# A change to a kernel

A Trainium2 kernel in raw Bass. Each change is traced through the code before it is run; then its result is given, and at the end why.

## The inputs

From the reference program:

~~~python
kernel_name = 'mk_hybrid_d1_jaxref_r8_364c13'
~~~

The reference program's inputs, by name, type and shape:

~~~text
L0_attn_a_x: float32 [4, 512, 512]
L0_attn_a_w1: float32 [512, 512]
L0_attn_a_w2: float32 [512, 512]
L0_attn_a_b2: float32 [512]
L0_attn_a_sparse_mask: float32 [512, 512]
L0_attn_b_Wqkv: float32 [512, 384]
L0_attn_b_bqkv: float32 [384]
L0_attn_b_Wo: float32 [128, 512]
L0_attn_b_bo: float32 [512]
L0_ffn_weight: float32 [512, 512]
L0_ffn_bias: float32 [512]
L0_ffn_centroids: float32 [64, 512]
L0_ffn_assignments: int32 [512]
~~~

## The kernel

This version passes the check below.

~~~python
from contextlib import ExitStack
import concourse.bass as bass
from concourse import mybir
F32 = mybir.dt.float32
F32R = mybir.dt.float32r
I32 = mybir.dt.int32
ALU = mybir.AluOpType
ACT = mybir.ActivationFunctionType
AX = mybir.AxisListType
P = 128
NB, S, D = 4, 512, 512
TPB = S // P
NT = NB * TPB
KC = D // P
DH = D // 4
NC = 64
EPS = 1e-5
THRESHOLD = 0.01
INV_TEMPERATURE = 10.0
SCALE = float(DH) ** -0.5
T_BANKS = 4
M_BANKS = 4
FREED_BY_VECTOR = ("attn", "q", "k", "pv", "wo")
def schedule():
    o = []
    dense = []
    def step(*s):
        kind, what, b, t = s
        lag = 6 if dense and dense[0][0] == "dn2" and len(dense) > 2 else 1
        if kind == "M" and len(dense) > lag:
            o.append(("bias_f",) + dense.pop(0))
        while kind in ("blend", "masked") and any(d[1:] == (b, t) for d in dense):
            o.append(("bias_f",) + dense.pop(0))
        o.append(s)
        if kind == "M" and what in ("dn2", "dn4"):
            dense.append(s[1:])
    def transposed(what, b, t):
        step("T", what, b, t)
        step("lo", what, b, t)
    def residual(what, stage, b, t):
        step(what, "", b, t)
        step("stats", stage, b, t)
    for c in range(KC):
        step("T", "w2", 0, c)
        step("w1", "", 0, c)
        step("lo", "w2", 0, c)
    for c in range(KC - 1):
        step("M", "attn", 0, c)
    step("stats", 1, 0, 0)
    step("stats", 1, 0, 1)
    step("biases", "", 0, 0)
    step("stats", 1, 0, 2)
    step("norm", 1, 0, 0)
    step("stats", 1, 0, 3)
    step("norm", 1, 0, 1)
    step("T", "x1", 0, 0)
    step("T", "x1", 0, 1)
    step("norm", 1, 0, 2)
    step("lo", "x1", 0, 0)
    step("lo", "x1", 0, 1)
    step("norm", 1, 0, 3)
    step("M", "attn", 0, KC - 1)
    step("mask_attn", "", 0, 0)
    for t in range(1, TPB):
        step("mask_attn", "", 0, t)
        step("split_attn", "", 0, t - 1)
    step("split_attn", "", 0, TPB - 1)
    step("T", "x1", 0, 2)
    step("T", "x1", 0, 3)
    for t in range(2, TPB):
        step("lo", "x1", 0, t)
    step("onehot", "", 0, 0)
    for t in range(TPB):
        step("T", "ffn", 0, t)
        if t:
            step("norm", 1, 1, t - 1)
        if t >= 2:
            step("T", "x1", 1, t - 2)
        step("M", "y1", 0, t)
        if t:
            residual("x1", 2, 0, t - 1)
        step("lo", "ffn", 0, t)
        if t >= 2:
            step("lo", "x1", 1, t - 2)
        step("stats", 1, 1, t)
        if t >= 2:
            step("norm", 2, 0, t - 2)
    transposed("cen", 0, 0)
    for b in range(1, NB):
        for t in range(TPB):
            jobs = []
            if b == 1 and t < 2:
                jobs.append(("x1", 1, t + 2))
            if b == 1 or t + 1 < TPB:
                jobs.append(("x2", b - 1, t + (b > 1)))
            for job in jobs:
                step("T", *job)
            if b == 1 and t == 0:
                step("norm", 1, 1, TPB - 1)
            step("M", "y1", b, t)
            if t:
                residual("x1", 2, b, t - 1)
            elif b == 1:
                residual("x1", 2, 0, TPB - 1)
            for job in jobs:
                step("lo", *job)
            if b == 1 and t == 0:
                step("norm", 2, 0, TPB - 2)
            elif b == 1 and t == 1:
                step("norm", 2, 0, TPB - 1)
            elif t >= 2:
                step("norm", 2, b, t - 2)
            if b + 1 < NB:
                step("stats", 1, b + 1, t)
                if t:
                    step("norm", 1, b + 1, t - 1)
        step("M", "cl2", b - 1, 0)
        residual("x1", 2, b, TPB - 1)
        step("norm", 2, b, TPB - 2)
        if b + 1 < NB:
            step("norm", 1, b + 1, TPB - 1)
            for t in range(TPB):
                step("T", "x1", b + 1, t)
                if t == TPB - 1:
                    step("T", "x2", b, 0)
                step("M", "dn2", b - 1, t)
                if t == 0:
                    step("norm", 2, b, TPB - 1)
                step("lo", "x1", b + 1, t)
                if t == TPB - 1:
                    step("lo", "x2", b, 0)
                if t == 0:
                    step("T", "tc2", b - 1, 0)
                    step("logit2", "", b - 1, 0)
                if t == 2:
                    step("prob2", "", b - 1, 0)
    b = NB - 1
    step("T", "x2", b, 0)
    step("T", "x2", b, 1)
    step("norm", 2, b, TPB - 1)
    step("lo", "x2", b, 0)
    step("M", "dn2", b - 1, 0)
    step("lo", "x2", b, 1)
    step("T", "tc2", b - 1, 0)
    step("T", "x2", b, 2)
    step("T", "x2", b, 3)
    step("logit2", "", b - 1, 0)
    step("lo", "x2", b, 2)
    step("lo", "x2", b, 3)
    step("M", "dn2", b - 1, 1)
    for t in range(TPB):
        step("blend", 2, 0, t)
    step("prob2", "", b - 1, 0)
    last_batch_clusters(step, 2)
    residual("x2", 3, 0, 0)
    residual("x2", 3, 0, 1)
    step("norm", 3, 0, 0)
    residual("x2", 3, 0, 2)
    step("norm", 3, 0, 1)
    step("M", "dn2", b, TPB - 1)
    step("T", "x3", 0, 0)
    residual("x2", 3, 0, 3)
    step("norm", 3, 0, 2)
    step("T", "x3", 0, 1)
    step("lo", "x3", 0, 0)
    step("norm", 3, 0, 3)
    step("lo", "x3", 0, 1)
    step("T", "x3", 0, 2)
    step("rows", "", 0, 0)
    step("early", "q", 0, 0)
    step("early", "k", 0, 0)
    step("T", "x3", 0, 3)
    step("lo", "x3", 0, 2)
    step("early", "v", 0, 0)
    step("lo", "x3", 0, 3)
    blends = [("blend", 4, *divmod(n, TPB)) for n in range(NT - TPB)]
    for b in range(NB):
        step("M", "q", b, 0)
        if b:
            residual("x3", 4, b - 1, TPB - 1)
            step("norm", 4, b - 1, TPB - 2)
            transposed("x4", b - 1, 0)
        step("M", "k", b, 0)
        step("lo_q", "", b, 0)
        if b:
            step("norm", 4, b - 1, TPB - 1)
            transposed("x4", b - 1, 1)
        step("M", "v", b, 0)
        step("lo_k", "", b, 0)
        if b + 1 < NB:
            for t in range(TPB):
                step("bias_o", "", b, t)
                step("masked", "x2", b + 1, t)
            while b == 0 and dense:
                o.append(("bias_f",) + dense.pop(0))
        else:
            for t in range(TPB):
                step("bias_o", "", b, t)
        if b:
            transposed("x4", b - 1, 2)
            transposed("x4", b - 1, 3)
        for t in range(TPB):
            step("M", "sc", b, t)
            if t == 0:
                step("T", "v", b, 0)
            step("exp", "", b, t)
            if t == 0:
                step("lo", "v", b, 0)
        fill = [("dn4", b - 1, t) for t in range(TPB - 1)] if b else [("dn2", NB - 2, 2), ("dn2", NB - 2, 3)]
        if b == NB - 1:
            fill = fill[:2]
        if b:
            step("M", "cl4", b - 1, 0)
        if b + 1 < NB:
            residual("x2", 3, b + 1, 0)
        if b >= 2:
            for blend in blends[(b - 2) * TPB:(b - 2) * TPB + 2]:
                step(*blend)
        step("T", "p", b, 0)
        if len(fill) > 1:
            step("M", *fill.pop(0))
        step("lo", "p", b, 0)
        if b >= 2:
            for blend in blends[(b - 2) * TPB + 2:(b - 1) * TPB]:
                step(*blend)
        if b and b < NB - 1:
            step("T", "tc4", b - 1, 0)
            step("logit4", "", b - 1, 0)
        if b + 1 < NB:
            residual("x2", 3, b + 1, 1)
        step("T", "p", b, 1)
        if b + 1 < NB:
            step("norm", 3, b + 1, 0)
        if len(fill) > 1:
            step("M", *fill.pop(0))
        step("lo", "p", b, 1)
        step("T", "p", b, 2)
        step("T", "p", b, 3)
        step("lo", "p", b, 2)
        step("lo", "p", b, 3)
        if b + 1 < NB:
            step("norm", 3, b + 1, 1)
            residual("x2", 3, b + 1, 2)
            residual("x2", 3, b + 1, TPB - 1)
        else:
            step("T", "tc4", b - 1, 0)
            step("logit4", "", b - 1, 0)
            step("prob4", "", b - 1, 0)
        step("M" if b < NB - 1 else "early", *fill.pop(0))
        if b + 1 < NB:
            step("T", "x3", b + 1, 0)
            step("norm", 3, b + 1, 2)
            step("lo", "x3", b + 1, 0)
        step("M", "pv", b, 0)
        if b + 1 < NB:
            step("T", "x3", b + 1, 1)
            step("T", "x3", b + 1, 2)
            step("norm", 3, b + 1, TPB - 1)
            if b:
                step("M", "dn4", b - 1, TPB - 1)
        else:
            step("M", "dn4", b - 1, 1)
        step("lo_o", "", b, 0)
        if b + 1 < NB:
            step("lo", "x3", b + 1, 1)
            step("lo", "x3", b + 1, 2)
        if b and b < NB - 1:
            step("T", "x3", b + 1, TPB - 1)
            step("prob4", "", b - 1, 0)
        for t in range(TPB):
            step("M", "wo", b, t)
            if b == 0 and t == 0:
                step("T", "x3", b + 1, TPB - 1)
        if b + 1 < NB:
            step("lo", "x3", b + 1, TPB - 1)
        for t in range(TPB - 1):
            residual("x3", 4, b, t)
            if t:
                step("norm", 4, b, t - 1)
    b = NB - 1
    step("M", "dn4", b - 1, 2)
    step("T", "x4", b, 0)
    residual("x3", 4, b, TPB - 1)
    step("norm", 4, b, TPB - 2)
    step("T", "x4", b, 1)
    step("lo", "x4", b, 0)
    step("norm", 4, b, TPB - 1)
    step("lo", "x4", b, 1)
    step("M", "dn4", b - 1, 3)
    step("T", "x4", b, 2)
    step("T", "x4", b, 3)
    for blend in blends[2 * TPB:2 * TPB + 1]:
        step(*blend)
    step("lo", "x4", b, 2)
    step("lo", "x4", b, 3)
    for blend in blends[2 * TPB + 1:2 * TPB + 3]:
        step(*blend)
    last_batch_clusters(step, 4)
    step("M", "dn4", b, TPB - 1)
    step("blend", 4, b, 0)
    for n in range(NT):
        if n in (NT - 6, NT - 4, NT - 2):
            step("blend", 4, b, (n - NT + 8) // 2)
        step("out", "", *divmod(n, TPB))
    return o
def last_batch_clusters(step, stage):
    b, dense = NB - 1, f"dn{stage}"
    if stage == 4:
        step("early", "cl4", b, 0)
    step("M", f"cl{stage}", b, 0)
    step("T", f"tc{stage}", b, 0)
    step(f"logit{stage}", "", b, 0)
    if stage == 4:
        step("blend", 4, b - 1, TPB - 1)
    step("M", dense, b, 0)
    step("M", dense, b, 1)
    step(f"prob{stage}", "", b, 0)
    step(f"best{stage}", "", 0, 0)
    step(f"mask{stage}", "", 0, 0)
    step("M", dense, b, 2)
def program(nc, x_d, w1_d, w2_d, b2_d, sparse_d, wqkv_d, bqkv_d, wo_d, bo_d, ffn_d, fb_d, cen_d,
            assign_d, out_d):
    STEPS = schedule()
    T_AT = {}
    M_AT = {}
    for s in STEPS:
        if s[0] == "T":
            T_AT[s[1:]] = len(T_AT)
        if s[0] in ("best2", "best4"):
            T_AT[s[0], 0, 0] = len(T_AT)
        if s[0] in ("mask2", "mask4"):
            M_AT[s[0], 0, 0] = len(M_AT)
        if s[0] == "M":
            M_AT[s[1:]] = len(M_AT)
    M_JOBS = list(M_AT)
    STAT_AT = {s[1:]: n for n, s in enumerate([s for s in STEPS if s[0] == "stats"])}
    MASK_AT = {s[1:]: n for n, s in enumerate([s for s in STEPS if s[0] == "masked"])}
    BIAS_F_AT = {s[1:]: n for n, s in enumerate([s for s in STEPS if s[0] == "bias_f"])}
    BLEND_AT = {s[1:]: n for n, s in enumerate([s for s in STEPS if s[0] == "blend"])}
    BIAS_AT = {s[2:]: n for n, s in enumerate([s for s in STEPS if s[0] == "bias_o"])}
    NORM_AT = {s[1:]: n for n, s in enumerate([s for s in STEPS if s[0] == "norm"])}
    HI_JOBS = [j for j in T_AT if j[0] not in ("tc2", "tc4", "best2", "best4")]
    HI_AT = {j: n for n, j in enumerate(HI_JOBS)}
    SOFT = [(s[0][-1], s[2]) for s in STEPS if s[0] in ("logit2", "logit4")]
    assert list(T_AT.values()) == [T_AT[j] for j in [
        (s[1:] if s[0] == "lo" else ("tc" + s[0][-1], s[2], 0) if s[0] in ("logit2", "logit4") else (s[0], 0, 0))
        for s in STEPS if s[0] in ("lo", "logit2", "logit4", "best2", "best4")]]
    ctx = ExitStack()
    with ctx:
        def sb(name, shape, dt=F32):
            return ctx.enter_context(nc.sbuf_tensor(name, shape, dt))
        def sem(name):
            return ctx.enter_context(nc.semaphore(name))
        x_tok = sb("x_tok", [P, NT, D])
        y_tok = sb("y_tok", [P, NT, D])
        odd_hi = sb("odd_hi", [P, KC, S], F32R)
        odd_lo = sb("odd_lo", [P, KC, S], F32R)
        even_hi = sb("even_hi", [P, KC, S], F32R)
        even_lo = sb("even_lo", [P, KC, S], F32R)
        xn_odd = sb("xn_odd", [P, TPB, D])
        xn_even = sb("xn_even", [P, TPB, D])
        w2_raw = sb("w2_raw", [P, KC, D])
        w1_raw = y_tok[:, KC:2 * KC, :]
        ffn_raw = w2_raw
        w1_hi, w1_lo = even_hi, even_lo
        w2t_hi = sb("w2t_hi", [P, KC, D], F32R)
        w2t_lo = sb("w2t_lo", [P, KC, D], F32R)
        pt_hi, pt_lo = w2t_hi, w2t_lo
        sparse = y_tok[:, NT - 2 * KC:NT - KC, :]
        attn_f = y_tok[:, NT - KC:NT, :]
        attn_hi = sb("attn_hi", [P, KC, D], F32R)
        attn_lo = sb("attn_lo", [P, KC, D], F32R)
        ffn_hi = sb("ffn_hi", [P, KC, D], F32R)
        ffn_lo = sb("ffn_lo", [P, KC, D], F32R)
        cen_hl = sb("cen_hl", [P, KC, 2 * NC], F32R)
        wqkv_raw = y_tok[:, 2 * KC:3 * KC, 0:3 * DH]
        wo_raw = y_tok[:, NT - 3, :]
        wqkv_hi = sb("wqkv_hi", [P, KC, 3 * DH], F32R)
        wqkv_lo = sb("wqkv_lo", [P, KC, 3 * DH], F32R)
        wo_hi = sb("wo_hi", [P, D], F32R)
        wo_lo = sb("wo_lo", [P, D], F32R)
        p_tok = w2_raw
        gelu = y_tok[:, NT - 2:NT, :]
        q_hi = attn_hi[:, 0, :]
        q_lo = attn_hi[:, 1, :]
        k_hi = attn_hi[:, 2, :]
        k_lo = attn_hi[:, 3, :]
        v_hi = attn_lo[:, 0, :]
        v_lo = attn_lo[:, 1, :]
        o_hi = attn_lo[:, 2, :]
        o_lo = attn_lo[:, 3, :]
        vt = sb("vt", [P, S])
        lg = sb("lg", [P, S])
        cen_raw = lg[0:NC, :]
        cl = sb("cl", [P, TPB, NC])
        ce = sb("ce", [P, TPB, NC])
        best = sb("best", [P, TPB, NC])
        best1 = sb("best1", [P, NC])
        onehot = sb("onehot", [P, D], F32R)
        assign = y_tok[:, 2, :].bitcast(I32)
        cluster = sb("cluster", [P, 1])
        csel = sb("csel", [P, P], F32R)
        csel1 = sb("csel1", [NC, 1])
        rows = sb("rows", [P, D])
        ident = sb("ident", [P, P])
        ones = sb("ones", [P, P], F32R)
        bias1 = sb("bias1", [P, D], F32R)
        bias_f = sb("bias_f", [P, D])
        bias_raw = y_tok[0:33, 0, :]
        bqkv = sb("bqkv", [P, 3])
        bo = sb("bo", [P, D])
        half = sb("half", [P, 1])
        st = sb("st", [P, 2, 6])
        mv = sb("mv", [P, 4 * NT, 2])
        ve = sb("ve", [P, 4 * NT])
        rstd = sb("rstd", [P, 4 * NT])
        nbias = sb("nbias", [P, 4 * NT])
        mx = sb("mx", [P, NT])
        nmx = sb("nmx", [P, NT])
        den = sb("den", [P, NT])
        rden = sb("rden", [P, NT])
        cmx = sb("cmx", [P, TPB])
        csum = sb("csum", [P, TPB])
        crec = sb("crec", [P, TPB])
        qsel = sb("qsel", [P, 2, NT])
        t_bank = [ctx.enter_context(nc.psum_tensor(f"t_bank{i}", [P, 512], F32)) for i in range(T_BANKS)]
        m_bank = [ctx.enter_context(nc.psum_tensor(f"m_bank{i}", [P, 512], F32)) for i in range(M_BANKS)]
        ld = {k: sem("ld_" + k) for k in ("sparse", "x0", "x1", "x2", "x3", "ffn", "cen",
                                          "wqkv", "wo", "small", "rows", "bias", "bias_f")}
        ld_w2 = [sem(f"ld_w2_{c}") for c in range(KC)]
        ld_w1 = [sem(f"ld_w1_{c}") for c in range(KC)]
        consts = sem("consts")
        t_done = sem("t_done")
        t_hi = sem("t_hi")
        t_free = sem("t_free")
        m_done = sem("m_done")
        m_act = sem("m_act")
        m_dve = sem("m_dve")
        m_hi = sem("m_hi")
        stats_done = sem("stats_done")
        rstd_done = sem("rstd_done")
        norm_done = sem("norm_done")
        w1_hi_done = sem("w1_hi_done")
        w1_split = sem("w1_split")
        attn_hi_done = sem("attn_hi_done")
        attn_split = sem("attn_split")
        bias_hi = sem("bias_hi")
        bias_split = sem("bias_split")
        late_split = sem("late_split")
        x1_done = sem("x1_done")
        x2_done = sem("x2_done")
        out_done = sem("out_done")
        bo_added = sem("bo_added")
        biased = sem("biased")
        y_masked = sem("y_masked")
        max_done = sem("max_done")
        c_shift = sem("c_shift")
        c_exp = sem("c_exp")
        csel_done = sem("csel_done")
        rows_done = sem("rows_done")
        blended = sem("blended")
        queries_done = sem("queries_done")
        best_done = sem("best_done")
        onehot_done = sem("onehot_done")
        chain = sem("chain")
        pchain = sem("pchain")
        stored = sem("stored")
        def m_freed(m):
            if M_JOBS[m][0] == "mask2":
                return rows_done, 1
            dve = M_JOBS[m][0] in FREED_BY_VECTOR
            n = sum((j[0] in FREED_BY_VECTOR) == dve and j[0] not in ("mask2", "mask4") for j in M_JOBS[:m + 1])
            return (m_dve if dve else m_act), n
        def feat(tensor, t):
            return tensor[:, :, t * P:(t + 1) * P]
        def clustered_in(b):
            return (odd_hi, odd_lo) if b == NB - 1 else (even_hi, even_lo)
        def f32(ap):
            return ap.bitcast(F32)
        def split_of(what, b, t):
            if what in ("x1", "x3"):
                return feat(odd_hi, t), feat(odd_lo, t)
            if what in ("x2", "x4"):
                hi, lo = clustered_in(b)
                return feat(hi, t), feat(lo, t)
            if what == "w2":
                return w2t_hi[:, t, :], w2t_lo[:, t, :]
            if what == "ffn":
                return ffn_hi[:, t, :], ffn_lo[:, t, :]
            if what == "cen":
                return cen_hl[:, :, 0:NC], cen_hl[:, :, NC:2 * NC]
            if what == "v":
                return v_hi, v_lo
            return feat(pt_hi, t), feat(pt_lo, t)
        def bank_view(what, bank):
            if what == "cen":
                return bank[:, 0:KC * NC].rearrange("p (k c) -> p k c", k=KC)
            if what in ("w2", "ffn", "v"):
                return bank[:, :]
            return bank[:, :].rearrange("p (k c) -> p k c", k=KC)
        block = ctx.enter_context(nc.Block())
        @block.sync
        def _(sp):
            rows_of = lambda d: d.rearrange("(c p) n -> p c n", p=P)
            def load_x(b):
                sp.dma_start(x_tok[:, b * TPB:(b + 1) * TPB, :], rows_of(x_d[b])).then_inc(ld[f"x{b}"], 16)
            for c in range(KC):
                cols = slice(c * P, (c + 1) * P)
                sp.dma_start(w2_raw[:, :, cols], rows_of(w2_d[:, cols])).then_inc(ld_w2[c], 16)
                sp.dma_start(w1_raw[:, c, :], w1_d[cols, :]).then_inc(ld_w1[c], 16)
            sp.dma_start(bias_raw[0:1, :], b2_d.rearrange("(a n) -> a n", a=1)).then_inc(ld["rows"], 16)
            sp.dma_start(bias_raw[32:33, :], b2_d.rearrange("(a n) -> a n", a=1)).then_inc(ld["rows"], 16)
            sp.dma_start(bias_f[:, :], fb_d.rearrange("(a n) -> a n", a=1).broadcast_to([P, D])).then_inc(ld["bias_f"], 16)
            sp.dma_start(bqkv[:, :], bqkv_d.rearrange("(j p) -> p j", p=P),
                          allow_slow_non_contiguous=True).then_inc(ld["small"], 16)
            sp.dma_start(assign, assign_d.rearrange("(a n) -> a n", a=1).broadcast_to([P, D])).then_inc(ld["small"], 16)
            sp.dma_start(bo[:, :], bo_d.rearrange("(a n) -> a n", a=1).broadcast_to([P, D])).then_inc(ld["bias"], 16)
            load_x(0)
            sp.dma_start(sparse, rows_of(sparse_d)).then_inc(ld["sparse"], 16)
            sp.dma_start(cen_raw, cen_d).then_inc(ld["cen"], 16)
            sp.wait_ge(t_done, T_AT["w2", 0, KC - 1] + 1)
            sp.dma_start(ffn_raw[:, :, :], rows_of(ffn_d)).then_inc(ld["ffn"], 16)
            load_x(1)
            sp.wait_ge(attn_split, KC)
            sp.dma_start(wo_raw, wo_d).then_inc(ld["wo"], 16)
            sp.dma_start(wqkv_raw, rows_of(wqkv_d)).then_inc(ld["wqkv"], 16)
            load_x(2)
            load_x(3)
            outs = [b * TPB + t for kind, _, b, t in STEPS if kind == "out"]
            for at, n in enumerate(outs):
                sp.wait_ge(out_done, at + 1)
                sp.dma_start(out_d[n // TPB, (n % TPB) * P:(n % TPB + 1) * P, :], x_tok[:, n, :]).then_inc(stored, 16)
            sp.wait_ge(stored, 16 * NT)
        @block.gpsimd
        def _(pool):
            pchained = [0]
            def link(ins):
                pchained[0] += 1
                ins.then_inc(pchain, 1)
                pool.wait_ge(pchain, pchained[0])
            pool.memset(ident[:, :], 0.0).then_inc(pchain, 1)
            pchained[0] += 1
            pool.wait_ge(pchain, 1)
            pool.affine_select(out=ident[:, :], in_=ident[:, :], compare_op=ALU.not_equal, fill=1.0,
                               base=0, pattern=[[-1, P]], channel_multiplier=1).then_inc(consts, 1)
            pool.memset(half[:, :], -0.5).then_inc(consts, 1)
            pool.memset(f32(ones[:, :]), 1.0).then_inc(consts, 1)
            pool.memset(f32(bias1[:, :]), 0.0).then_inc(consts, 1)
            pool.memset(f32(csel[:, :]), 0.0).then_inc(consts, 1)
            pool.memset(best[:, :, :], 0.0).then_inc(consts, 1)
            pool.iota(cluster[:, :], pattern=[[0, 1]], base=0, channel_multiplier=1,
                      allow_small_or_imprecise_dtypes=True).then_inc(consts, 1)
            pieces = [("hi", c) for c in range(KC + 1)] + [("lo", c) for c in range(KC + 1)]
            def split_late(part, c):
                if (part, c) == ("hi", 0):
                    pool.wait_ge(ld["wqkv"], 16)
                    pool.wait_ge(ld["wo"], 16)
                if (part, c) == ("lo", 0):
                    pool.wait_ge(late_split, KC + 1)
                raw = wo_raw if c == KC else wqkv_raw[:, c, :]
                hi = wo_hi[:, :] if c == KC else wqkv_hi[:, c, :]
                lo = wo_lo[:, :] if c == KC else wqkv_lo[:, c, :]
                if part == "hi":
                    pool.tensor_copy(hi, raw).then_inc(late_split, 1)
                else:
                    pool.tensor_tensor(lo, raw, f32(hi), ALU.subtract).then_inc(late_split, 1)
            for kind, what, b, t in STEPS:
                n = b * TPB + t
                if kind == "stats":
                    at = STAT_AT[what, b, t]
                    i = (what - 1) * NT + n
                    pool.wait_ge(stats_done, at + 1)
                    link(pool.tensor_scalar(ve[:, i:i + 1], mv[:, i, 1:2], EPS, None, ALU.add))
                    link(pool.tensor_tensor(rstd[:, i:i + 1], ve[:, i:i + 1], half[:, :], ALU.pow))
                    pool.tensor_scalar(nbias[:, i:i + 1], mv[:, i, 0:1], rstd[:, i:i + 1], -1.0, ALU.mult,
                                       ALU.mult).then_inc(rstd_done, 1)
                    if (what == 2 and b >= 1 or what == 1 and b >= 2) and pieces:
                        split_late(*pieces.pop(0))
                elif kind == "bias_f":
                    if BIAS_F_AT[what, b, t] == 0:
                        pool.wait_ge(ld["bias_f"], 16)
                    pool.wait_ge(*m_freed(M_AT[what, b, t]))
                    pool.tensor_tensor(y_tok[:, n, :], y_tok[:, n, :], bias_f[:, :], ALU.add).then_inc(biased, 1)
                elif kind == "masked" and (what, b, t) in MASK_AT:
                    pool.wait_ge(rows_done, 1)
                    pool.wait_ge(biased, BIAS_F_AT["dn2", b, t] + 1)
                    pool.tensor_tensor(y_tok[:, n, :], y_tok[:, n, :], rows[:, :], ALU.mult).then_inc(y_masked, 1)
                elif kind == "bias_o":
                    pool.wait_ge(norm_done, NORM_AT[3, b, t] + 1)
                    if n == 0:
                        pool.wait_ge(ld["bias"], 16)
                    pool.tensor_tensor(x_tok[:, n, :], x_tok[:, n, :], bo[:, :], ALU.add).then_inc(bo_added, 1)
        @block.scalar
        def _(act):
            for kind, what, b, t in STEPS:
                n = b * TPB + t
                if kind == "biases":
                    act.wait_ge(ld["rows"], 32)
                    act.wait_ge(consts, 7)
                    act.activation(bias1[32:33, :], bias_raw[32:33, :], ACT.Copy).then_inc(bias_hi, 1)
                    act.activation(bias1[0:1, :], bias_raw[0:1, :], ACT.Copy).then_inc(bias_hi, 1)
                elif kind == "w1":
                    act.wait_ge(ld_w1[t], 16)
                    act.activation(w1_hi[:, t, :], w1_raw[:, t, :], ACT.Copy).then_inc(w1_hi_done, 1)
                elif kind == "norm":
                    i = (what - 1) * NT + n
                    dst = (xn_odd, xn_even)[(what - 1) % 2]
                    act.wait_ge(rstd_done, STAT_AT[what, b, t] + 1)
                    if b:
                        act.wait_ge(t_done, T_AT[f"x{what}", b - 1, t] + 1)
                    elif what >= 3:
                        act.wait_ge(t_done, T_AT[f"x{what - 2}", NB - 1, t] + 1)
                    act.activation(dst[:, t, :], x_tok[:, n, :], ACT.Identity, bias=nbias[:, i:i + 1],
                                   scale=rstd[:, i:i + 1]).then_inc(norm_done, 1)
                elif kind == "T" and (what, b, t) in HI_AT:
                    j = T_AT[what, b, t]
                    act.wait_ge(t_done, j + 1)
                    if what == "x1" and b >= 1:
                        act.wait_ge(m_done, M_AT["y1", b - 1, t] + 1)
                    elif what == "x2" and b == NB - 1:
                        act.wait_ge(m_done, M_AT["y1", b, t] + 1)
                    elif what == "x2":
                        act.wait_ge(m_done, (M_AT["dn2", b - 1, t] if b else M_AT["attn", 0, KC - 1]) + 1)
                    elif what == "x3":
                        act.wait_ge(m_done, (M_AT["v", b - 1, 0] if b else M_AT["dn2", NB - 1, t]) + 1)
                    elif what == "x4" and b == NB - 1:
                        act.wait_ge(m_done, M_AT["v", b, 0] + 1)
                    elif what == "x4":
                        act.wait_ge(m_done, (M_AT["dn4", b - 1, t] if b else M_AT["dn2", NB - 2, t]) + 1)
                    elif what in ("p", "v") and b >= 1:
                        act.wait_ge(m_done, M_AT["pv", b - 1, 0] + 1)
                    elif what in ("p", "v"):
                        act.wait_ge(m_done, M_AT["y1", NB - 1, TPB - 1] + 1)
                    act.activation(split_of(what, b, t)[0], bank_view(what, t_bank[j % T_BANKS]), ACT.Copy).then_inc(t_hi, 1)
                elif kind == "split_attn":
                    act.wait_ge(*m_freed(M_AT["attn", 0, t]))
                    act.activation(attn_hi[:, t, :], attn_f[:, t, :], ACT.Copy).then_inc(attn_hi_done, 1)
                elif kind == "M" and what != "attn" and what != "wo":
                    m = M_AT[what, b, t]
                    bank = m_bank[m % M_BANKS]
                    if what != "sc":
                        act.wait_ge(m_done, m + 1)
                    if what == "y1":
                        if n >= 2:
                            act.wait_ge(x1_done, n - 1)
                        act.activation(gelu[:, n % 2, :], bank[:, :], ACT.Gelu).then_inc(m_act, 1)
                    elif what in ("dn2", "dn4"):
                        if what == "dn4":
                            act.wait_ge(x2_done, n + 1)
                        elif n == 2 * KC:
                            act.wait_ge(late_split, 2 * KC + 2)
                        elif n == NT - 2:
                            act.wait_ge(x1_done, NT)
                        act.activation(y_tok[:, n, :], bank[:, :], ACT.Copy).then_inc(m_act, 1)
                    elif what in ("cl2", "cl4"):
                        if what == "cl2" and b:
                            act.wait_ge(t_done, T_AT["tc2", b - 1, 0] + 1)
                        if what == "cl4":
                            act.wait_ge(t_done, (T_AT["tc4", b - 1, 0] if b else T_AT["tc2", NB - 1, 0]) + 1)
                        act.activation(lg[:, :], bank[:, :], ACT.Copy).then_inc(m_act, 1)
                    elif what in ("q", "k"):
                        if b:
                            act.wait_ge(m_done, M_AT["sc", b - 1, TPB - 1] + 1)
                        j = "qk".index(what)
                        if b == 0 and what == "q":
                            act.wait_ge(ld["small"], 32)
                        act.activation((q_hi, k_hi)[j], bank[:, :], ACT.Identity,
                                       bias=bqkv[:, j:j + 1]).then_inc(m_hi, 1)
                    elif what == "v":
                        if b:
                            act.wait_ge(t_done, T_AT["v", b - 1, 0] + 1)
                        else:
                            act.wait_ge(late_split, 2 * KC + 2)
                        act.activation(vt[:, :], bank[:, :], ACT.Identity, bias=bqkv[:, 2:3]).then_inc(m_act, 1)
                    elif what == "pv":
                        if b:
                            act.wait_ge(m_done, M_AT["wo", b - 1, TPB - 1] + 1)
                        act.activation(o_hi, bank[:, :], ACT.Copy).then_inc(m_hi, 1)
                elif kind == "exp":
                    m = M_AT["sc", b, t]
                    act.wait_ge(max_done, n + 1)
                    if b:
                        act.wait_ge(t_done, T_AT["p", b - 1, t] + 1)
                    act.activation(p_tok[:, t, :], m_bank[m % M_BANKS][:, :], ACT.Exp, bias=nmx[:, n:n + 1],
                                   scale=SCALE, accum_out=den[:, n:n + 1]).then_inc(m_act, 1)
                elif kind in ("logit2", "logit4"):
                    act.wait_ge(c_shift, SOFT.index((kind[-1], b)) + 1)
                    act.activation(ce[:, :, :], cl[:, :, :], ACT.Exp, scale=INV_TEMPERATURE).then_inc(c_exp, 1)
                elif kind == "rows":
                    m = M_AT["mask2", 0, 0]
                    act.wait_ge(x2_done, TPB)
                    act.activation(rows[:, :], m_bank[m % M_BANKS][:, :], ACT.Copy).then_inc(rows_done, 1)
        @block.vector
        def _(dve):
            chained = [0]
            def link(ins):
                chained[0] += 1
                ins.then_inc(chain, 1)
                dve.wait_ge(chain, chained[0])
            for kind, what, b, t in STEPS:
                n = b * TPB + t
                if kind == "biases":
                    dve.wait_ge(bias_hi, 2)
                    dve.tensor_tensor(bias1[32:33, :], bias_raw[32:33, :], f32(bias1[32:33, :]),
                                      ALU.subtract).then_inc(bias_split, 1)
                elif kind == "lo":
                    j = T_AT[what, b, t]
                    hi, lo = split_of(what, b, t)
                    dve.wait_ge(t_hi, HI_AT[what, b, t] + 1)
                    dve.tensor_tensor(lo, bank_view(what, t_bank[j % T_BANKS]), f32(hi), ALU.subtract).then_inc(t_free, 1)
                elif kind == "stats":
                    i = (what - 1) * NT + n
                    at = STAT_AT[what, b, t]
                    if what == 1:
                        dve.wait_ge(ld[f"x{b}"], 16)
                    elif what == 4:
                        dve.wait_ge(*m_freed(M_AT["wo", b, t]))
                    else:
                        dve.wait_ge((x1_done, x2_done)[what - 2], n + 1)
                    link(dve.bn_stats(st[:, at % 2, :], x_tok[:, n, :]))
                    dve.bn_aggr(mv[:, i, :], st[:, at % 2, :]).then_inc(stats_done, 1)
                elif kind == "w1":
                    dve.wait_ge(w1_hi_done, t + 1)
                    dve.tensor_tensor(w1_lo[:, t, :], w1_raw[:, t, :], f32(w1_hi[:, t, :]),
                                      ALU.subtract).then_inc(w1_split, 1)
                elif kind == "mask_attn":
                    m = M_AT["attn", 0, t]
                    if t == 0:
                        dve.wait_ge(ld["sparse"], 16)
                    dve.wait_ge(m_done, m + 1)
                    dve.tensor_tensor(attn_f[:, t, :], m_bank[m % M_BANKS][:, :], sparse[:, t, :],
                                      ALU.mult).then_inc(m_dve, 1)
                elif kind == "split_attn":
                    dve.wait_ge(attn_hi_done, t + 1)
                    dve.tensor_tensor(attn_lo[:, t, :], attn_f[:, t, :], f32(attn_hi[:, t, :]),
                                      ALU.subtract).then_inc(attn_split, 1)
                elif kind == "onehot":
                    dve.wait_ge(consts, 7)
                    dve.wait_ge(ld["small"], 32)
                    dve.tensor_scalar(onehot[:, :], assign, cluster[:, 0:1], None, ALU.is_equal)\
                       .then_inc(onehot_done, 1)
                elif kind == "x1":
                    dve.wait_ge(*m_freed(M_AT["y1", b, t]))
                    dve.tensor_tensor(x_tok[:, n, :], x_tok[:, n, :], gelu[:, n % 2, :], ALU.add).then_inc(x1_done, 1)
                elif kind == "blend":
                    dve.wait_ge(biased, BIAS_F_AT["dn%d" % what, b, t] + 1)
                    dve.wait_ge(queries_done, SOFT.index((str(what), b)) + 1)
                    dve.scalar_tensor_tensor(out=y_tok[:, n, :], in0=y_tok[:, n, :],
                                             scalar=qsel[:, what // 2 - 1, n:n + 1], in1=x_tok[:, n, :],
                                             op0=ALU.mult, op1=ALU.add).then_inc(blended, 1)
                elif kind == "out" or kind == "x2" and b == 0:
                    m = M_AT["mask2" if kind == "x2" else "mask4", 0, 0]
                    dve.wait_ge(m_done, m + 1)
                    dve.wait_ge(blended, BLEND_AT[2 if kind == "x2" else 4, b, t] + 1)
                    ins = dve.copy_predicated(x_tok[:, n, :], m_bank[m % M_BANKS][:, :].bitcast(I32), y_tok[:, n, :])
                    ins.then_inc(out_done if kind == "out" else x2_done, 1)
                elif kind == "x2":
                    dve.wait_ge(y_masked, MASK_AT[kind, b, t] + 1)
                    dve.scalar_tensor_tensor(out=x_tok[:, n, :], in0=y_tok[:, n, :], scalar=qsel[:, 0, n:n + 1],
                                             in1=x_tok[:, n, :], op0=ALU.mult, op1=ALU.add).then_inc(x2_done, 1)
                elif kind in ("lo_q", "lo_k"):
                    c = ("lo_q", "lo_k").index(kind)
                    m = M_AT["qk"[c], b, 0]
                    hi, lo = ((q_hi, q_lo), (k_hi, k_lo))[c]
                    dve.wait_ge(m_hi, 3 * b + c + 1)
                    dve.scalar_tensor_tensor(out=lo, in0=m_bank[m % M_BANKS][:, :], scalar=bqkv[:, c:c + 1],
                                             in1=f32(hi), op0=ALU.add, op1=ALU.subtract).then_inc(m_dve, 1)
                elif kind == "lo_o":
                    m = M_AT["pv", b, 0]
                    dve.wait_ge(*m_freed(M_AT["sc", b, TPB - 1]))
                    link(dve.reciprocal(rden[:, n:n + TPB], den[:, n:n + TPB]))
                    dve.wait_ge(m_hi, 3 * b + 3)
                    dve.tensor_tensor(o_lo, m_bank[m % M_BANKS][:, :], f32(o_hi), ALU.subtract).then_inc(m_dve, 1)
                elif kind == "exp":
                    m = M_AT["sc", b, t]
                    dve.wait_ge(m_done, m + 1)
                    link(dve.tensor_reduce(out=mx[:, n:n + 1], in_=m_bank[m % M_BANKS][:, :], op=ALU.max, axis=AX.X))
                    dve.tensor_scalar(nmx[:, n:n + 1], mx[:, n:n + 1], -SCALE, None, ALU.mult).then_inc(max_done, 1)
                elif kind == "x3":
                    m = M_AT["wo", b, t]
                    dve.wait_ge(m_done, m + 1)
                    dve.wait_ge(bo_added, BIAS_AT[b, t] + 1)
                    dve.scalar_tensor_tensor(out=x_tok[:, n, :], in0=m_bank[m % M_BANKS][:, :],
                                             scalar=rden[:, n:n + 1], in1=x_tok[:, n, :],
                                             op0=ALU.mult, op1=ALU.add).then_inc(m_dve, 1)
                elif kind in ("logit2", "logit4"):
                    tc = T_AT["tc" + kind[-1], b, 0]
                    at = SOFT.index((kind[-1], b))
                    bank = t_bank[tc % T_BANKS][:, :].rearrange("p (t h c) -> p t c h", t=TPB, h=2)
                    dve.wait_ge(t_done, tc + 1)
                    if at:
                        dve.wait_ge(c_exp, at)
                    dve.tensor_reduce(out=cl[:, :, :], in_=bank, op=ALU.add, axis=AX.X).then_inc(t_free, 1)
                    dve.wait_ge(t_free, tc + 1)
                    link(dve.tensor_reduce(out=cmx[:, :], in_=cl[:, :, :], op=ALU.max, axis=AX.X))
                    dve.tensor_tensor(cl[:, :, :], cl[:, :, :], cmx[:, :].unsqueeze(2).broadcast_to([P, TPB, NC]),
                                      ALU.subtract).then_inc(c_shift, 1)
                elif kind in ("prob2", "prob4"):
                    at = SOFT.index((kind[-1], b))
                    late = kind == "prob4"
                    dve.wait_ge(c_exp, at + 1)
                    link(dve.tensor_reduce(out=csum[:, :], in_=ce[:, :, :], op=ALU.add, axis=AX.X))
                    link(dve.reciprocal(crec[:, :], csum[:, :]))
                    link(dve.tensor_tensor(cl[:, :, :], ce[:, :, :], crec[:, :].unsqueeze(2).broadcast_to([P, TPB, NC]),
                                           ALU.mult))
                    dve.tensor_scalar(qsel[:, int(late), b * TPB:(b + 1) * TPB], crec[:, :], THRESHOLD, None,
                                      ALU.is_gt).then_inc(queries_done, 1)
                    if late and b == 0:
                        link(dve.tensor_copy(best[:, :, :], cl[:, :, :]))
                    else:
                        link(dve.tensor_tensor(best[:, :, :], best[:, :, :], cl[:, :, :], ALU.max))
                elif kind in ("best2", "best4"):
                    tm = T_AT[kind, 0, 0]
                    dve.tensor_reduce(out=best1[:, :], in_=best[:, :, :].rearrange("p t c -> p c t"), op=ALU.max,
                                      axis=AX.X).then_inc(best_done, 1)
                    dve.wait_ge(t_done, tm + 1)
                    dve.tensor_reduce(out=csel1[:, :], in_=t_bank[tm % T_BANKS][0:NC, 0:P], op=ALU.max,
                                      axis=AX.X).then_inc(t_free, 1)
                    dve.wait_ge(t_free, tm + 1)
                    dve.tensor_scalar(csel[0:NC, :], csel1[:, :].broadcast_to([NC, P]), THRESHOLD, None,
                                      ALU.is_gt).then_inc(csel_done, 1)
        @block.tensor
        def _(pe):
            pe.wait_ge(consts, 7)
            def products(bank, pairs, bias=None, first=True, last=True):
                count = 3 * len(pairs) + (bias is not None)
                n = 0
                for (a_hi, a_lo), (w_hi, w_lo) in pairs:
                    for a, w in ((a_hi, w_hi), (a_lo, w_hi), (a_hi, w_lo)):
                        ins = pe.matmul(bank, a, w, start=(first and n == 0), stop=(last and n == count - 1))
                        n += 1
                if bias is not None:
                    pe.wait_ge(bias_split, 1)
                    ins = pe.matmul(bank, ones[:, :], bias[:, :], start=False, stop=True)
                return ins
            def t_free_for(j):
                if j >= T_BANKS:
                    pe.wait_ge(t_free, j - T_BANKS + 1)
                return t_bank[j % T_BANKS]
            def m_free_for(m):
                if m >= M_BANKS:
                    pe.wait_ge(*m_freed(m - M_BANKS))
                return m_bank[m % M_BANKS][:, :]
            def split_ready(what, b, t):
                pe.wait_ge(t_free, T_AT[what, b, t] + 1)
            def columns_of(kind, what, b):
                if kind == "early":
                    return slice(0, S // 2)
                return slice(S // 2 if ("early", what, b, 0) in STEPS else 0, S)
            def chunks_of(kind, what, b, t):
                if kind == "early":
                    return range(KC // 2)
                return range(KC // 2 if ("early", what, b, t) in STEPS else 0, KC)
            for kind, what, b, t in STEPS:
                n = b * TPB + t
                if kind == "T":
                    j = T_AT[what, b, t]
                    bank = t_free_for(j)
                    if what in ("x1", "x2", "x3", "x4"):
                        stage = int(what[1])
                        src = (xn_odd, xn_even)[(stage - 1) % 2][:, t, :]
                        pe.wait_ge(norm_done, NORM_AT[stage, b, t] + 1)
                        blocks = [src[:, c * P:(c + 1) * P] for c in range(KC)]
                    elif what in ("w2", "ffn"):
                        raw = w2_raw if what == "w2" else ffn_raw
                        if what == "w2":
                            pe.wait_ge(ld_w2[t], 16)
                        elif t == 0:
                            pe.wait_ge(ld["ffn"], 16)
                        blocks = [raw[:, c, t * P:(t + 1) * P] for c in range(KC)]
                    elif what == "cen":
                        pe.wait_ge(ld["cen"], 16)
                        blocks = [cen_raw[:, c * P:(c + 1) * P] for c in range(KC)]
                    elif what == "v":
                        pe.wait_ge(*m_freed(M_AT["v", b, 0]))
                        blocks = [vt[:, c * P:(c + 1) * P] for c in range(KC)]
                    elif what == "p":
                        pe.wait_ge(*m_freed(M_AT["sc", b, t]))
                        blocks = [p_tok[:, t, c * P:(c + 1) * P] for c in range(KC)]
                    else:
                        pe.wait_ge(*m_freed(M_AT["cl" + what[-1], b, 0]))
                        blocks = [lg[:, c * P:(c + 1) * P] for c in range(TPB)]
                    for c, blk in enumerate(blocks):
                        r = blk.shape[0]
                        ins = pe.transpose(bank[:, c * r:(c + 1) * r], blk, ident[0:r, 0:r])
                    ins.then_inc(t_done, 1)
                elif kind == "M" and what == "attn":
                    pe.wait_ge(w1_split, t + 1)
                    split_ready("w2", 0, t)
                    for i in range(TPB):
                        rows_i = slice(i * P, (i + 1) * P)
                        ins = products(m_bank[i][:, :], [((w1_hi[:, t, rows_i], w1_lo[:, t, rows_i]),
                                                          (w2t_hi[:, t, :], w2t_lo[:, t, :]))],
                                       first=t == 0, last=t == KC - 1)
                        if t == KC - 1:
                            ins.then_inc(m_done, 1)
                elif kind in ("M", "early"):
                    m = M_AT[what, b, t]
                    bank = m_free_for(m)
                    tokens = columns_of(kind, what, b)
                    tiles = tokens.stop // P
                    cols = slice(t * P, (t + 1) * P)
                    if what == "y1":
                        split_ready("x1", b, t)
                        for c in range(KC):
                            if n == 0:
                                pe.wait_ge(attn_split, c + 1)
                            ins = products(bank, [((odd_hi[:, c, cols], odd_lo[:, c, cols]),
                                                   (attn_hi[:, c, :], attn_lo[:, c, :]))],
                                           bias1 if c == KC - 1 else None, first=c == 0, last=c == KC - 1)
                    elif what in ("cl2", "cl4"):
                        if what == "cl2" and b == 0:
                            split_ready("cen", 0, 0)
                        split_ready("x" + what[-1], b, tiles - 1)
                        for c in range(KC):
                            for h, a in enumerate(clustered_in(b)):
                                ins = pe.matmul(bank[:, tokens], cen_hl[:, c, :], a[:, c, tokens],
                                                start=(c + h == 0), stop=(c == KC - 1 and h == 1))
                    elif what in ("dn2", "dn4"):
                        if what == "dn2" and n == 0:
                            split_ready("ffn", 0, KC - 1)
                        hi, lo = clustered_in(b)
                        chunks = chunks_of(kind, what, b, t)
                        ins = products(bank, [((hi[:, c, cols], lo[:, c, cols]),
                                               (ffn_hi[:, c, :], ffn_lo[:, c, :])) for c in chunks],
                                       first=0 in chunks, last=KC - 1 in chunks)
                    elif what in ("q", "k", "v"):
                        w = slice("qkv".index(what) * DH, ("qkv".index(what) + 1) * DH)
                        if kind == "early" and what == "q":
                            pe.wait_ge(late_split, 2 * KC + 2)
                        if what == "q":
                            split_ready("x3", b, tiles - 1)
                        ins = products(bank[:, tokens], [((wqkv_hi[:, c, w], wqkv_lo[:, c, w]),
                                                          (odd_hi[:, c, tokens], odd_lo[:, c, tokens]))
                                                         for c in range(KC)])
                    elif what == "sc":
                        if t == 0:
                            pe.wait_ge(*m_freed(M_AT["k", b, 0]))
                        ins = products(bank, [((q_hi[:, cols], q_lo[:, cols]), (k_hi, k_lo))])
                    elif what == "pv":
                        split_ready("v", b, 0)
                        split_ready("p", b, TPB - 1)
                        ins = products(bank, [((v_hi[:, c * P:(c + 1) * P], v_lo[:, c * P:(c + 1) * P]),
                                               (pt_hi[:, c, :], pt_lo[:, c, :])) for c in range(KC)])
                    elif what == "wo":
                        if t == 0:
                            pe.wait_ge(*m_freed(M_AT["pv", b, 0]))
                        ins = products(bank, [((o_hi[:, cols], o_lo[:, cols]), (wo_hi[:, :], wo_lo[:, :]))])
                    if kind == "M":
                        ins.then_inc(m_done, 1)
                elif kind in ("best2", "best4"):
                    j = T_AT[kind, 0, 0]
                    bank = t_free_for(j)
                    pe.wait_ge(best_done, 1 + (kind == "best4"))
                    pe.transpose(bank[0:NC, 0:P], best1[:, :], ident[:, :]).then_inc(t_done, 1)
                elif kind in ("mask2", "mask4"):
                    m = M_AT[kind, 0, 0]
                    bank = m_free_for(m)
                    pe.wait_ge(csel_done, 1 + (kind == "mask4"))
                    pe.wait_ge(onehot_done, 1)
                    pe.matmul(bank[:, :], csel[:, :], onehot[:, :], start=True, stop=True).then_inc(m_done, 1)
_INS = ["L0_attn_a_x", "L0_attn_a_w1", "L0_attn_a_w2", "L0_attn_a_b2", "L0_attn_a_sparse_mask", "L0_attn_b_Wqkv",
        "L0_attn_b_bqkv", "L0_attn_b_Wo", "L0_attn_b_bo", "L0_ffn_weight", "L0_ffn_bias", "L0_ffn_centroids",
        "L0_ffn_assignments"]
def kernel(**inputs):
    import numpy as np
    import concourse.bacc as bacc
    from concourse.bass_utils import run_bass_kernel_spmd
    nc = bacc.Bacc("TRN2", target_bir_lowering=False, num_devices=1)
    arrays, args = {}, []
    for name in _INS:
        a = np.ascontiguousarray(inputs[name])
        arrays[f"in_{name}"] = a
        args.append(nc.dram_tensor(f"in_{name}", a.shape, mybir.dt.from_np(a.dtype), kind="ExternalInput").ap())
    out = nc.dram_tensor("out", (NB, S, D), F32, kind="ExternalOutput").ap()
    program(nc, *args, out)
    r = run_bass_kernel_spmd(nc, [arrays], core_ids=[0])
    return r.results[0]["out"]
~~~

## The check

Each version is built for the chip and then run in the instruction-level simulator with its race detector on. The run must end, and the outputs must be finite and agree with the reference within bounds. A version can fail by a data race, a semaphore race, a deadlock, NaN or inf, wrong values, a read of memory that it has not written, or a refusal by the build. The simulator fills memory that was never written with NaN and refuses most reads of bytes that still belong to an earlier tile.

## Change 1, to the kernel above

~~~diff
--- before.py
+++ after.py
@@ -165,6 +165,7 @@
     step("lo", "x3", 0, 0)
     step("norm", 3, 0, 3)
     step("lo", "x3", 0, 1)
+    step("early", "dn2", b - 1, 2)
     step("T", "x3", 0, 2)
     step("rows", "", 0, 0)
     step("early", "q", 0, 0)
~~~

### Trace

1. The diff has one hunk, in `schedule()`: `step("early", "dn2", b - 1, 2)` is added after `step("lo", "x3", 0, 1)` and before `step("T", "x3", 0, 2)`. There b = NB - 1 = 3, so the step is ("early", "dn2", 2, 2). It touches the tensor queue, the PSUM bank of job ("dn2", 2, 2), its chunk range, and the wait in `m_free_for`.

2. Who consumes the new step? In `step`, only kind "M" pops or appends to `dense`, so the bias_f order is unchanged. `T_AT`, `M_AT`, `STAT_AT` and the assert ignore kind "early". Scalar, vector, gpsimd and sync have no branch for it. Only the tensor queue acts, through `elif kind in ("M", "early")`. The bookkeeping stays intact.

3. Are the chunks split correctly? `chunks_of("early", ...)` gives range(0, 2), first=True, last=False. The later M step finds ("early", "dn2", 2, 2) in STEPS and takes range(2, 4), first=False, last=True. Six matmuls each, the second half adding to the first. The arithmetic covers all four chunks once.

4. Are the operands valid at the new place? `clustered_in(2)` is even_hi, even_lo. The x2 split of batch 2 was complete before M dn2 (2,0). The next writer of token tile 2 there is x4 batch 0, which waits `M_AT["dn2", NB - 2, t]`. Batch 3 uses odd_hi/odd_lo. The operands hold.

5. Which bank does the job own? ("dn2", 2, 2) gets its M_AT from its M step. Main-loop dn2 steps cover batches 0 and 1; the tail before the attention loop covers (2,0), (2,1) and (3,0) to (3,3). (2,2) appears only in `fill` for b == 0. Jobs through dn2 (3,3): attn 4, y1 16, cl2 4, dn2 14, mask2 1, total 39, so dn2 (3,3) has m = 38.

6. From there the M steps are q 39, k 40, v 41, sc 42, 43, 44, 45. At b = 0 the cl4 step is skipped, and after `step("T", "p", 0, 0)` comes `step("M", *fill.pop(0))`, so dn2 (2,2) has m = 46, bank 46 % 4 = 2. Bank 2 also serves m = 38 and m = 42, which is sc (0,0).

7. What does the early step wait for? `m = M_AT[what, b, t]`, then `bank = m_free_for(m)`, which does `pe.wait_ge(*m_freed(m - M_BANKS))`, that is m_freed(42). "sc" is not in FREED_BY_VECTOR, so the semaphore is m_act. The count over jobs 0 to 42, without mask2: y1 16, cl2 4, dn2 14, v 1, sc 1, giving 36. The wait is m_act >= 36.

8. Can m_act reach 36 while the tensor queue stands here? The increments before this point are y1 16 + cl2 4 + dn2 14 = 34. The 35th is in the v branch of scalar, behind `act.wait_ge(m_done, m + 1)` with m = 41. The 36th is the exp of sc (0,0), behind `act.wait_ge(max_done, n + 1)`, whose vector side waits `m_done` >= 43.

9. Who raises m_done to 42 and 43? Only the tensor queue, at M v (0,0) and M sc (0,0). Both stand after the added step in STEPS, and the tensor instruction stream is followed in its own program order; a blocked wait on it keeps all later matmuls from issue. m_done therefore stays at 39. Scalar's m_act stops at 34. The wait needs 36, so the cycle closes.

10. Does another engine break the cycle? Vector only increments m_dve, t_free and others; m_act has scalar as its only source. T x3 tiles 2 and 3 also follow the stuck wait, so scalar halts at its T x3 copy on t_done, even before v.

11. Do the existing early steps have the same shape? Early q has m = 39 and waits m_freed(35), k 36 and v 37, all jobs already issued. Early dn4 sits directly before pv, with only one job between, so its wait names an issued job. The new step is the only one that runs eight jobs ahead of its number with four banks.

12. Had the wait passed, bank 2 would carry a partial sum across sc (0,0), which writes bank 2 with start=True. That fault is never reached.

13. Weighing: operands and chunk arithmetic hold, but the tensor queue waits for m_act >= 36 while its own later matmuls are needed for 35 and 36. This is certain on every schedule and comes before any altered data is written. The forecast is that the run stops in a deadlock.

Verdict before the run: it deadlocks (chance of passing: 2 in 100).

### Result

The version deadlocked.

~~~text
DeadlockException: Deadlock detected!
simulate(): machine quiescent with 29 timeline(s) still parked — deadlock:
  core 0 I-1776: parked on SemWait { wait: SyncWait { sync_type: semaphore, id: 123, ant_name: Some("t_hi"), wait_mode: sem_ge_imm, wait_value: Some(44), wait_reg: None }, receive_overhead_ns: 7 }
  core 0 I-3154: parked on SemWait { wait: SyncWait { sync_type: semaphore, id: 126, ant_name: Some("m_act"), wait_mode: sem_ge_imm, wait_value: Some(36), wait_reg: None }, receive_overhead_ns: 29 }
[cut]
~~~

## Why change 1 failed

Another version passed the same check. Against the failing version:

~~~diff
--- before.py
+++ after.py
@@ -46,27 +46,29 @@
         step("lo", "w2", 0, c)
     for c in range(KC - 1):
         step("M", "attn", 0, c)
-    step("stats", 1, 0, 0)
-    step("stats", 1, 0, 1)
+    step("M", "attn", 0, KC - 1)
+    for t in range(2):
+        step("stats", 1, 0, t)
     step("biases", "", 0, 0)
-    step("stats", 1, 0, 2)
     step("norm", 1, 0, 0)
-    step("stats", 1, 0, 3)
-    step("norm", 1, 0, 1)
+    for t in range(2, TPB):
+        step("stats", 1, 0, t)
+        step("norm", 1, 0, t - 1)
+    step("norm", 1, 0, TPB - 1)
+    step("mask_attn", "", 0, 0)
+    step("mask_attn", "", 0, 1)
+    step("split_attn", "", 0, 0)
     step("T", "x1", 0, 0)
     step("T", "x1", 0, 1)
-    step("norm", 1, 0, 2)
     step("lo", "x1", 0, 0)
-    step("lo", "x1", 0, 1)
-    step("norm", 1, 0, 3)
-    step("M", "attn", 0, KC - 1)
-    step("mask_attn", "", 0, 0)
-    for t in range(1, TPB):
-        step("mask_attn", "", 0, t)
-        step("split_attn", "", 0, t - 1)
-    step("split_attn", "", 0, TPB - 1)
+    step("mask_attn", "", 0, 2)
+    step("split_attn", "", 0, 1)
+    step("mask_attn", "", 0, 3)
+    step("split_attn", "", 0, 2)
+    step("split_attn", "", 0, 3)
     step("T", "x1", 0, 2)
     step("T", "x1", 0, 3)
+    step("lo", "x1", 0, 1)
     for t in range(2, TPB):
         step("lo", "x1", 0, t)
     step("onehot", "", 0, 0)
@@ -165,7 +167,6 @@
     step("lo", "x3", 0, 0)
     step("norm", 3, 0, 3)
     step("lo", "x3", 0, 1)
-    step("early", "dn2", b - 1, 2)
     step("T", "x3", 0, 2)
     step("rows", "", 0, 0)
     step("early", "q", 0, 0)
~~~

The message parks one instruction on m_act >= 36. That is the value the added `step("early", "dn2", b - 1, 2)` asks for. Its job ("dn2", 2, 2) takes its number from the later `step("M", *fill.pop(0))`, so m = 46 after q 39, k 40, v 41 and sc 42 to 45. `pe.wait_ge(*m_freed(m - M_BANKS))` therefore waits for job 42, sc (0,0), to be freed.

The m_act count through job 42 is 16 y1, 4 cl2, 14 dn2, 1 v and 1 sc, or 36. When the tensor queue reaches the step, only jobs 0 to 38 are issued, so m_act can reach just 34. Increments 35 and 36 need the matmuls of v and sc (0,0), which stand later on that same queue.

The parked t_hi >= 44 fits vector's `lo` of x3 tile 2: 43 earlier hi copies exist, and tile 2's transpose is behind the stuck wait.

In the repair, the removal of the early step cures the cycle. The rule comes from the code: a queue's wait may not need an increment that only its own later instructions enable. A chip would hang too: the debugging page lists unsatisfiable semaphore waits as a cause of hangs (not run).

The trace in hindsight. The forecast was right. Steps 7 to 9 decided it; the message prints the 36 that step 7 counted, and its t_hi value 44 agrees with step 10's halt at the transposes of x3. One sentence of step 2 is false: in `step`, kinds "blend" and "masked" also pop from `dense`, not only "M". Kind "early" does neither, so the conclusion of step 2 stands. Step 11 leaves out `step("early", "cl4", b, 0)`, whose M step follows at once, so its wait also names an issued job. The result leaves step 12 open: the partial sum in bank 2 that sc (0,0) would overwrite with start=True was never reached (not run). The passing version has no early dn2 (2,2), so it does not have that second fault.

To carry over. When part of a job is issued early in a schedule whose bank numbers come from the later full step, compute the job's number and check that the job M_BANKS before it is already issued at the new place.
